# A change to a kernel

A Trainium2 kernel in raw Bass. Each change is traced through the code before it is run; then its result is given, and at the end why.

## The inputs

From the reference program:

~~~python
kernel_name = 'mk_conv_attn_hybrid_d2_conv_nhwc384_0b9d5f'
~~~

The reference program's inputs, by name, type and shape:

~~~text
x: float32 [8, 32, 32, 384]
L0_conv_qkv_w: float32 [384, 1152]
L0_conv_qkv_b: float32 [1152]
L0_conv_proj_w: float32 [384, 384]
L0_conv_proj_b: float32 [384]
L0_conv_rel_pos_h: float32 [63, 64]
L0_conv_rel_pos_w: float32 [63, 64]
L1_attn_Wq: float32 [384, 384]
L1_attn_Wk: float32 [384, 384]
L1_attn_Wv: float32 [384, 384]
L1_attn_Wo: float32 [384, 384]
L1_attn_bo: float32 [384]
L1_ffn_c_fc_1: float32 [1536, 32]
L1_ffn_c_fc_2: float32 [1, 12]
L1_ffn_c_proj_1: float32 [32, 1536]
L1_ffn_c_proj_2: float32 [12, 1]
~~~

## The kernel

This version passes the check below. Parts that the changes do not touch are left out, as marked.

~~~python
from contextlib import ExitStack
import concourse.bass as bass
from concourse import mybir
F32 = mybir.dt.float32
F16 = mybir.dt.float16
BF16 = mybir.dt.bfloat16
ALU = mybir.AluOpType
ACT = mybir.ActivationFunctionType
AX = mybir.AxisListType
P = 128
IMG = 32
T = IMG * IMG
NT = T // P
C = 384
NC_ = C // P
NH = 6
HD = 64
NPAIR = NH // 2
# ... lines 19 to 21 left out
FF = 1536
NF = FF // P
FA, FB = 32, 12
# ... lines 25 to 35 left out
def slot(h):
    return (h % 2) * NPAIR + h // 2
def own(h):
    return slice(0, HD) if h % 2 == 0 else slice(HD, P)
# ... lines 40 to 45 left out
class Mem:
    def xin_hi(self, c, t0, t1):
        return self.xin[:, t0:t1, c * P:(c + 1) * P].bitcast(F16)[:, :, 0:P]
    def xin_lo(self, c, t0, t1):
        return self.xin[:, t0:t1, c * P:(c + 1) * P].bitcast(F16)[:, :, P:2 * P]
def allocate(nc, ctx, m):
    def sb(name, shape, dt):
        return ctx.enter_context(nc.sbuf_tensor(name, shape, dt))
    m.wqkv_hi = [sb(f"wqkv{n}_hi", [P, NC_, 3 * C], F16) for n in range(2)]
    m.wqkv_lo = [sb(f"wqkv{n}_lo", [P, NC_, 3 * C], F16) for n in range(2)]
    m.wo_hi = [sb(f"wo{n}_hi", [P, NC_, C], F16) for n in range(2)]
    m.wo_lo = [sb(f"wo{n}_lo", [P, NC_, C], F16) for n in range(2)]
    m.bqk = sb("bqk", [P, 2 * NPAIR], F32)
    m.bv = sb("bv", [P, C], F32)
    m.bv16 = sb("bv16", [IMG + 1, C], F16)
    m.ones16 = sb("ones16", [IMG + 1, P], F16)
    m.bo = [sb(f"bo{n}", [P, C], F32) for n in range(2)]
    m.rel_hi = sb("rel_hi", [P, 2, NREL], F16)
    m.rel_lo = sb("rel_lo", [P, 2, NREL], F16)
    m.c1 = sb("c1", [3 * FA, FF], F16)
    m.cp = sb("cp", [P, NF, FA], F32)
    m.cf2 = sb("cf2", [P, FB], F32)
    m.f2sum = sb("f2sum", [P, 1], F32)
    m.cp2 = sb("cp2", [P, FB], F32)
    m.spread = sb("spread", [P, FA], F32)
    m.group = sb("group", [P, NC_, C], F32)
    m.ident = sb("ident", [P, P], F32)
# ... lines 73 to 77 left out
    m.xin = sb("xin", [P, NT, C], F32)
    m.x = sb("x", [P, NT, C], F32)
    m.hT = sb("hT", [P, NC_, T], F16)
    m.lT = sb("lT", [P, NC_, T], F16)
    m.o = sb("o", [P, NT, C], F32)
# ... lines 83 to 88 left out
    m.p32 = sb("p32", [P, RING, 2, BANK], F32)
# ... lines 90 to 97 left out
    m.rowt = sb("rowt", [NT, P], F16)
    m.mxp = sb("mxp", [P, 2, 2, NT], F32)
    m.nm = sb("nm", [P, 2, NT], F16)
    m.rs = sb("rs", [P, 2, 4], F32)
    m.ps = ctx.enter_context(nc.psum_tensor("ps", [P, 8, BANK], F32))
class Prologue:
# ... lines 104 to 112 stand in the diff
            self.pieces.append((w0[:, k, :].rearrange("p (a b) -> p a b", a=3), m.wqkv_hi[0][:, k, :].rearrange("p (a b) -> p a b", a=3),
                                m.wqkv_lo[0][:, k, :].rearrange("p (a b) -> p a b", a=3)))
        for i, w in enumerate((d.wq, d.wk, d.wv)):
            self.pieces.append((w.rearrange("(k p) n -> p k n", p=P), m.wqkv_hi[1][:, :, i * C:(i + 1) * C], m.wqkv_lo[1][:, :, i * C:(i + 1) * C]))
        for n, w in enumerate((d.proj_w, d.wo)):
            self.pieces.append((w.rearrange("(k p) n -> p k n", p=P), m.wo_hi[n][:, :, :], m.wo_lo[n][:, :, :]))
# ... lines 119 to 142 stand in the diff
        act.wait_ge(self.loads[i % self.NS], 16 * (i // self.NS + 1))
        self.nc.scalar.activation(hi, self.stage[i % self.NS], ACT.Copy).then_inc(self.s["hi_done"], 1)
    def weight_low(self, dve, i):
        _, hi, lo = self.pieces[i]
        dve.wait_ge(self.s["hi_done"], i + 1)
        self.nc.vector.tensor_tensor(lo, self.stage[i % self.NS], hi, ALU.subtract).then_inc(self.s["lo_done"], 1)
    def scalar(self, act):
        nc, m, d, s, norm, qkv = self.nc, self.m, self.d, self.s, self.norm, self.qkv
        act.dma_start(m.bqk[:, :], d.qkv_b[0:2 * C].rearrange("(m p) -> p m", p=P), allow_slow_non_contiguous=True).then_inc(s["biases_in"], 16)
# ... lines 152 to 180 stand in the diff
        nc.vector.memset(m.qc[0:HD, NPAIR:NH, :], 0.0)
# ... lines 182 to 189 stand in the diff
            if n % 2 == 1:
                dve.wait_ge(norm.s["stats"], norm.s.at("stats", n + 1))
                norm.aggregate(dve, n // 2)
        for i in range(2):
            self.weight_low(dve, i)
        dve.wait_ge(norm.s["mean_mm"], norm.s.at("mean_mm", 1))
        norm.mean_out(dve, 6).then_inc(norm.s["mean_out"], 1)
        dve.wait_ge(norm.s["mean_out"], norm.s.at("mean_out", 1))
        norm.deviations(dve)
        self.weight_low(dve, 2)
        self.weight_low(dve, 3)
        dve.wait_ge(norm.s["var_mm"], norm.s.at("var_mm", 1))
        norm.eps(dve, 7).then_inc(norm.s["var_eps"], 1)
        norm.shifts(dve)
# ... lines 204 to 232 stand in the diff
        def done(name):
            count[name] += 1
            pool.wait_ge(s[name], count[name])
        def fill(ap, value, made="filled"):
            nc.gpsimd.memset(ap, value).then_inc(s[made], 1)
            done(made)
        def carve(ap, op, fill_value, base, pattern, mult, made="filled"):
            nc.gpsimd.affine_select(out=ap, in_=ap, compare_op=op, fill=fill_value, base=base, pattern=pattern, channel_multiplier=mult).then_inc(s[made], 1)
            done(made)
        fill(m.ident[:, :], 0.0)
        carve(m.ident[:, :], ALU.not_equal, 1.0, 0, [[-1, P]], 1, "ident_made")
        fill(m.group[:, :, :], 1.0 / GC)
        for k in range(NC_):
            gk = m.group[:, k, :].rearrange("p (g r) -> p g r", r=GC)
            carve(gk, ALU.is_ge, 0.0, k * P, [[-GC, C // GC], [0, GC]], 1)
        for k in range(NC_):
            gk = m.group[:, k, :].rearrange("p (g r) -> p g r", r=GC)
            carve(gk, ALU.is_ge, 0.0, GC - 1 - k * P, [[GC, C // GC], [0, GC]], -1, "group_made")
# ... lines 251 to 253 left out
        fill(m.bv16[:, :], 0.0, "bv_made")
        fill(m.ones16[:, :], 1.0)
        fill(m.v[:, :, :, HD:HD + 1], 1.0)
        for base_h, sl in ((HD, 0), (0, NPAIR)):
            kh = m.ka0[base_h:base_h + IMG, sl, :].rearrange("p (a b) -> p a b", a=IMG)
            kw = m.ka0[base_h + IMG:base_h + 2 * IMG, sl, :].rearrange("p (a b) -> p a b", a=IMG)
            fill(m.ka0[base_h:base_h + HD, sl, :], 0.0)
            carve(kh, ALU.not_equal, 1.0, 0, [[-1, IMG], [0, IMG]], 1)
            carve(kw, ALU.not_equal, 1.0, 0, [[0, IMG], [-1, IMG]], 1, "filled" if sl == 0 else "ka_made")
# ... lines 263 to 272 left out
        for j in range(4):
            carve(m.spread[j * FA:(j + 1) * FA, :], ALU.not_equal, 1.0, 0, [[-1, FA]], 1, "filled" if j < 3 else "made")
        for i in range(NPAIR):
            pool.wait_ge(qkv.s["lo"], qkv.s.at("lo", 2 * i + 2))
            for parity in range(2):
                qkv.turn(pool, 1, i, parity)
        pool.wait_ge(qkv.s["turned_lo"], qkv.s.at("turned_lo", NH))
        pool.wait_ge(s["biases_in"], 16 * 6)
# ... lines 281 to 315 stand in the diff
        self.each, self.image = each, 0
    def of(self, image):
        view = Counters.__new__(Counters)
        view.handles, view.each, view.image = self.handles, self.each, image
        return view
    def __getitem__(self, name):
        return self.handles[name]
    def at(self, name, n):
        return self.image * self.each[name] + n
def flat(ap):
    return ap.rearrange("p a b -> p (a b)")
def tiles(ap):
    return ap.rearrange("p (t q) -> p t q", q=P)
class Norm:
    COUNTS = dict(transposed=6, copied=6, stats=6, agg=3, mean_mm=1, mean_out=1, dev=2, dev2=1, var_mm=1, var_eps=1, rstd=1, shift=1,
                  normed=6, hi=6, lo=6)
# ... lines 332 to 338 stand in the diff
    def transposes(self, pe, n, bank):
        c, hf = n // 2, n % 2
        for t in range(4 * hf, 4 * hf + 4):
            mm = self.nc.tensor.transpose(self.m.ps[:, bank, (t % 4) * P:(t % 4 + 1) * P], self.m.xin[:, t, c * P:(c + 1) * P], self.m.ident[:, :])
        return mm
    def copy(self, act, n, bank):
        self.nc.scalar.activation(self.unit(n), tiles(self.m.ps[:, bank, :]), ACT.Copy).then_inc(self.s["copied"], 1)
    def stats(self, dve, n, bank):
        return self.nc.vector.bn_stats(self.m.gstats[:, n % 2, :], self.m.ps[:, bank, :])
# ... lines 348 to 350 left out
    def average(self, pe, bank, value):
        for i in range(NC_):
            near = [k for k in range(NC_) if abs(k - i) <= 1]
            for k in near:
                mm = self.nc.tensor.matmul(self.m.ps[:, bank, i:i + 1], self.m.group[:, k, i * P:(i + 1) * P], value(k),
                                           start=(k == near[0]), stop=(k == near[-1]))
        return mm
    def means(self, pe, bank):
        pe.wait_ge(self.s["agg"], self.s.at("agg", NC_))
        return self.average(pe, bank, lambda k: self.m.gmv[:, k, 0:1])
    def mean_out(self, dve, bank):
        return self.nc.vector.tensor_copy(self.mean_g, self.m.ps[:, bank, 0:NC_])
    def deviations(self, dve):
        nc, s, m = self.nc, self.s, self.m
        nc.vector.tensor_tensor(self.dev, m.gmv[:, :, 0], self.mean_g, ALU.subtract).then_inc(s["dev"], 1)
# ... lines 366 to 369 left out
    def variances(self, pe, bank):
        pe.wait_ge(self.s["dev2"], self.s.at("dev2", 1))
        return self.average(pe, bank, lambda k: self.tvar[:, k:k + 1])
    def eps(self, dve, bank):
        return self.nc.vector.tensor_scalar(self.veps, self.m.ps[:, bank, 0:NC_], 1e-5, None, ALU.add)
    def root(self, pool):
        self.nc.gpsimd.tensor_tensor(self.rstd, self.veps, self.m.minus_half[:, 0:NC_], ALU.pow).then_inc(self.s["rstd"], 1)
    def shifts(self, dve):
        dve.wait_ge(self.s["rstd"], self.s.at("rstd", 1))
        self.nc.vector.scalar_tensor_tensor(self.shift, self.mean_g, -1.0, self.rstd, ALU.mult, ALU.mult).then_inc(self.s["shift"], 1)
    def normalise(self, act, n):
        c, s = n // 2, self.s
        if n == 0:
# ... lines 383 to 410 stand in the diff
    def low_dve(self, dve, n):
        self.subtract(dve, self.nc.vector, n, "lo_dve")
    def subtract(self, eng, engine, n, name):
# ... lines 414 to 420 stand in the diff
            self.low_wait(pe, n)
class Projections:
    COUNTS = (dict(mm=6, hi=12, lo=12, turned_hi=6, turned_lo=6, rel_mm=4, rel_hi=16, rel_lo=16, v_mm=8, v32=8, v_lo=8), dict(mm=6, hi=12, lo=12, v_mm=8, v32=8, v_lo=8))
    def __init__(self, nc, m, layer, s):
        self.nc, self.m, self.layer, self.s = nc, m, layer, s
        self.wh, self.wl = m.wqkv_hi[layer], m.wqkv_lo[layer]
        self.ka = m.ka0 if layer == 0 else m.qb
        self.order = (0, 1, 2, 3, 4, 5) if layer == 0 else (0, 3, 1, 4, 2, 5)
        self.bank = (6, 4, 2, 4, 2, 4) if layer == 0 else (0, 2, 4, 6, 0, 2)
        self.before = (0, 0, 0, 4, 6, 8) if layer == 0 else (0, 0, 0, 0, 2, 4)
    def high(self, k, t0, t1):
        return self.m.xin_hi(k, t0, t1) if self.layer == 0 else self.m.hT[:, k, t0 * P:t1 * P]
    def low(self, k, t0, t1):
        return self.m.xin_lo(k, t0, t1) if self.layer == 0 else self.m.lT[:, k, t0 * P:t1 * P]
    def out2(self, i):
        return flat(self.m.ps[:, self.bank[i]:self.bank[i] + 2, :])
    def pair_products(self, pe, i, input_ready=None, part=(0, 2 * 3 * NC_), channel_ready=None):
        nc, m, s = self.nc, self.m, self.s
        if self.before[i] and part[0] == 0:
            pe.wait_ge(s["lo"], s.at("lo", self.before[i]))
# ... lines 441 to 445 left out
        for n, j in order[part[0]:part[1]]:
# ... lines 447 to 451 left out
            mm = nc.tensor.matmul(m.ps[:, self.bank[i] + j, :], w[:, k, self.order[i] * P:(self.order[i] + 1) * P], x(k, 4 * j, 4 * j + 4),
# ... lines 453 to 459 left out
    def pair_high(self, act, i, heads=(0, 1)):
        nc, m, s = self.nc, self.m, self.s
        act.wait_ge(s["mm"], s.at("mm", i + 1))
        f = self.order[i]
        for e in heads:
            h = 2 * (f % NPAIR) + e
            dst = m.qa if f < NPAIR else self.ka
            if self.layer == 0:
                nc.scalar.activation(dst[own(h), slot(h), :], self.out2(i)[own(h), :], ACT.Identity, bias=m.bqk[own(h), f:f + 1]).then_inc(s["hi"], 1)
            else:
                nc.scalar.activation(dst[own(h), slot(h), :], self.out2(i)[own(h), :], ACT.Copy).then_inc(s["hi"], 1)
    def pair_low(self, dve, i, heads=(0, 1)):
        nc, m, s, layer = self.nc, self.m, self.s, self.layer
        f = self.order[i]
        for e in heads:
            h = 2 * (f % NPAIR) + e
            is_q = f < NPAIR
            src = m.qa if is_q else self.ka
            if layer == 0:
                dst = m.qb[own(h), slot(h), :] if is_q else m.kc[own(h), slot(h), :]
            else:
                dst = m.qa[other(h), slot(h), :] if is_q else m.kc[own(h), slot(h), :]
            dve.wait_ge(s["hi"], s.at("hi", 2 * i + e + 1))
            if layer == 0:
                last = nc.vector.scalar_tensor_tensor(dst, self.out2(i)[own(h), :], m.bqk[own(h), f:f + 1], src[own(h), slot(h), :],
                                                      ALU.add, ALU.subtract)
            else:
                last = nc.vector.tensor_tensor(dst, self.out2(i)[own(h), :], src[own(h), slot(h), :], ALU.subtract)
            if is_q:
                last = nc.vector.tensor_copy(m.qc[own(h), slot(h), :], src[own(h), slot(h), :])
            elif layer == 1:
                last = nc.vector.tensor_copy(self.ka[other(h), slot(h), :], src[own(h), slot(h), :])
            last.then_inc(s["lo"], 1)
    def turned(self, part, p, parity):
        src, dst = ((self.m.qa, self.m.hT), (self.m.qb, self.m.lT))[part]
        rows = own(parity)
        return (dst[rows, p, :].rearrange("p (w h) -> p w h", w=IMG),
                src[rows, parity * NPAIR + p, :].rearrange("p (h w) -> p w h", h=IMG))
    def turn(self, pool, part, p, parity):
        dst, src = self.turned(part, p, parity)
        self.nc.gpsimd.tensor_scalar(dst, src, 1.0, 0.0, ALU.mult, ALU.add).then_inc(self.s[("turned_hi", "turned_lo")[part]], 1)
# ... lines 501 to 510 left out
    def rel_out(self, n):
        return self.m.ps[:, 2 * (1 - n % 2):2 * (1 - n % 2) + 2, :].rearrange("p k (i c) -> p (k i) c", c=P)[:, :, 0:NPAIR * IMG]
    def rel_products(self, pe, n):
# ... lines 514 to 516 left out
        if n == 0:
            pe.wait_ge(s["turned_hi"], s.at("turned_hi", NH))
            pe.wait_ge(s["turned_lo"], s.at("turned_lo", NH))
        for i in range(8):
# ... lines 521 to 523 left out
            for k, (r, q, turned) in enumerate(terms):
                for parity, axis in ((0, 0), (1, 0), (0, 1), (1, 1)):
                    rows = own(parity)
# ... lines 527 to 531 left out
        mm.then_inc(s["rel_mm"], 1)
    def rel_views(self, r, buf):
        n, parity, axis = r // 4, r // 2 % 2, r % 2
        b = self.rel_base(parity, axis)
        src = self.rel_out(n)[b:b + IMG, :, :].rearrange("p i (s w) -> p i s w", s=NPAIR)
# ... lines 537 to 540 left out
    def rel_high(self, act, r):
        act.wait_ge(self.s["rel_mm"], self.s.at("rel_mm", r // 4 + 1))
        src, dst = self.rel_views(r, self.m.qa)
        self.nc.scalar.activation(dst, src, ACT.Copy).then_inc(self.s["rel_hi"], 1)
    def rel_low(self, dve, r):
        dve.wait_ge(self.s["rel_hi"], self.s.at("rel_hi", r + 1))
        src, hi = self.rel_views(r, self.m.qa)
        _, lo = self.rel_views(r, self.m.qb)
        self.nc.vector.tensor_tensor(lo, src, hi, ALU.subtract).then_inc(self.s["rel_lo"], 1)
# ... lines 550 to 562 left out
    def v_high(self, act, t):
# ... lines 564 to 566 left out
        nc.scalar.activation(m.o[:, t, :], m.ps[:, 6 + t % 2, 0:C], ACT.Copy).then_inc(s["v32"], 1)
    def v_low(self, pool, t):
        pool.wait_ge(self.s["v32"], self.s.at("v32", t + 1))
        self.nc.gpsimd.tensor_tensor(self.m.v[:, t, :, HD + 1:VW], self.m.o[:, t, :].rearrange("p (h d) -> p h d", d=HD), self.m.v[:, t, :, 0:HD],
                                     ALU.subtract).then_inc(self.s["v_lo"], 1)
def flat_tile(ap):
    return ap if len(ap.shape) == 2 else ap.rearrange("p t q -> p (t q)")
class Attention:
# ... lines 575 to 578 left out
    def __init__(self, nc, m, layer, s, proj, norm=None, next_in=None):
# ... lines 580 to 594 left out
        self.prologue = [("max", 0, n) for n in range(self.NTL)]
# ... lines 596 to 640 left out
    def cols(self, i):
        hf, _, q0 = self.groups[i % self.NG]
# ... lines 643 to 649 left out
    def bank(self, u):
        return self.banks[self.index[u]]
    def use(self, pe, u):
# ... lines 653 to 655 left out
        bank = self.bank(u)
        if u[0] == "max":
            _, h, n = u
# ... lines 659 to 665 left out
        elif u[0] == "row":
            _, h = u
# ... lines 668 to 677 left out
        else:
            _, c, hf = u
# ... lines 680 to 686 left out
        hf, kt0, q0 = self.groups[g]
# ... lines 688 to 711 left out
        hf, kt0, q0 = self.groups[g]
# ... lines 713 to 757 left out
    def high_part(self, eng, i, copy, sem):
# ... lines 759 to 762 left out
        copy(m.ph[:, i % RING, :, 0:w], m.p32[:, i % RING, :, 0:w]).then_inc(sem, 1)
    def ot_high(self, act, u):
        _, c, hf = u
        act.wait_ge(self.s["use"], self.s.at("use", self.index[u] + 1))
        self.nc.scalar.activation(self.m.hT[:, c, hf * BANK:(hf + 1) * BANK], self.m.ps[:, self.bank(u), :], ACT.Copy).then_inc(self.s["ot_hi"], 1)
    def scalar(self, act):
        nc, m, s = self.nc, self.m, self.s
        for i in range(self.N):
# ... lines 771 to 774 left out
            nc.scalar.activation(m.p32[:, i % RING, :, 0:w], m.ps[:, 2 * (i % 2):2 * (i % 2) + 2, 0:w], ACT.Exp, scale=SCALE).then_inc(s["exp"], 1)
# ... lines 776 to 790 left out
    def release(self, dve, u):
        nc, m, s, r = self.nc, self.m, self.s, self.index[u]
        bank = self.bank(u)
        if u[0] == "max":
            _, h, n = u
            qt, kh, w = self.tiles[n]
            dve.wait_ge(s["use"], s.at("use", r + 1))
            nc.vector.reduce_max(m.mxp[:, h % 2, kh, qt:qt + 1], m.ps[:, bank, 0:w], AX.X).then_inc(s["free"], 1)
            if n == self.NTL - 1:
                self.combine(dve, h)
        elif u[0] == "row":
            _, h = u
# ... lines 803 to 805 left out
            nc.vector.tensor_copy(m.rowt[:, :], m.ps[0:NT, bank, 0:P // 2].bitcast(F16)).then_inc(s["free"], 1)
        elif u[0] == "unit":
            n = u[1]
            dve.wait_ge(self.norm_.s["copied"], self.norm_.s.at("copied", n + 1))
            self.norm_.stats(dve, n, bank).then_inc(s["free"], 1)
# ... lines 811 to 813 left out
        elif u[0] == "mean":
            dve.wait_ge(s["use"], s.at("use", r + 1))
            self.norm_.mean_out(dve, bank).then_inc(s["free"], 1)
            dve.wait_ge(s["free"], s.at("free", r + 1))
            self.norm_.deviations(dve)
        elif u[0] == "variance":
            dve.wait_ge(s["use"], s.at("use", r + 1))
            self.norm_.eps(dve, bank).then_inc(s["free"], 1)
            self.norm_.shifts(dve)
        else:
            _, c, hf = u
            dve.wait_ge(s["ot_hi"], s.at("ot_hi", 2 * c + hf + 1))
            half = slice(hf * BANK, (hf + 1) * BANK)
            nc.vector.tensor_tensor(m.lT[:, c, half], m.ps[:, bank, :], m.hT[:, c, half], ALU.subtract).then_inc(s["free"], 1)
    def combine(self, dve, h):
        nc, m, s, both = self.nc, self.m, self.s, self.both
# ... lines 830 to 833 left out
    def low_part(self, eng, engine, i, sem):
# ... lines 835 to 838 left out
        engine.tensor_tensor(m.pl[:, i % RING, :, 0:w], m.p32[:, i % RING, :, 0:w], m.ph[:, i % RING, :, 0:w], ALU.subtract).then_inc(sem, 1)
# ... lines 840 to 842 left out
        hf = self.groups[g][0]
# ... lines 844 to 882 left out
    def row_in(self, sp, h):
        m = self.m
        sp.wait_ge(self.s["free"], self.s.at("free", self.index[("row", h)] + 1))
        sp.dma_start(m.qc[mrow(h):mrow(h) + 1, slot(h), :].rearrange("p (a b) -> p a b", a=NT), m.rowt[:, :]).then_inc(self.s["row"], 16)
    def outputs_ready(self, eng, c, hf):
        eng.wait_ge(self.s["free"], self.s.at("free", self.index[("ot", c, hf)] + 1))
class OutProjection:
# ... lines 890 to 893 left out
    def bias(self, pool, t):
# ... lines 895 to 928 left out
    def add(self, dve, t):
# ... lines 930 to 933 left out
        nc.vector.tensor_tensor(m.x[:, t, :], m.ps[:, self.BANKS[t], 0:C], m.x[:, t, :], ALU.add).then_inc(s["added"], 1)
# ... lines 935 to 944 left out
    def root(self, pool, hf):
        t = slice(4 * hf, 4 * hf + 4)
        pool.wait_ge(self.s["eps"], self.s.at("eps", hf + 1))
        self.nc.gpsimd.tensor_tensor(self.m.ln[:, 1, t], self.m.ln[:, 0, t], self.m.minus_half[:, t], ALU.pow).then_inc(self.s["rstd"], 1)
    def shift(self, dve, hf):
        t = slice(4 * hf, 4 * hf + 4)
        dve.wait_ge(self.s["rstd"], self.s.at("rstd", hf + 1))
        self.nc.vector.scalar_tensor_tensor(self.m.ln[:, 2, t], self.m.mv[:, t, 0], -1.0, self.m.ln[:, 1, t], ALU.mult, ALU.mult).then_inc(self.s["shift"], 1)
    def norm(self, act, t, dst):
        act.wait_ge(self.s["shift"], self.s.at("shift", t // 4 + 1))
        self.nc.scalar.activation(dst[:, t, :], self.m.x[:, t, :], ACT.Identity, scale=self.m.ln[:, 1, t:t + 1],
                                  bias=self.m.ln[:, 2, t:t + 1]).then_inc(self.s["normed"], 1)
# ... lines 957 to 970 left out
        for hf in range(2):
            self.root(pool, hf)
class LayerNorm:
# ... lines 974 to 986 left out
    def high(self, act, hf, c):
        act.wait_ge(self.s["transposed"], self.s.at("transposed", 3 * hf + c + 1))
        self.nc.scalar.activation(self.m.hT[:, c, hf * BANK:(hf + 1) * BANK], self.m.ps[:, self.BANKS[hf][c], :], ACT.Copy).then_inc(self.s["hi"], 1)
# ... lines 990 to 998 left out
    def low(self, dve, hf, c):
        half = slice(hf * BANK, (hf + 1) * BANK)
        dve.wait_ge(self.s["hi"], self.s.at("hi", 3 * hf + c + 1))
        self.nc.vector.tensor_tensor(self.m.lT[:, c, half], self.m.ps[:, self.BANKS[hf][c], :], self.m.hT[:, c, half], ALU.subtract).then_inc(self.s["lo"], 1)
    def vector(self, dve):
        for hf in range(2):
            for c in range(NC_):
                self.low(dve, hf, c)
    def ready(self, pe, j, k):
        pe.wait_ge(self.s["lo"], self.s.at("lo", 3 * j + k + 1))
class FeedForward:
# ... lines 1010 to 1019 left out
    def scale(self, pool, t):
        pool.wait_ge(self.proj.s["added"], self.proj.s.at("added", t + 1))
        self.nc.gpsimd.tensor_tensor(self.scaled[:, t, :].rearrange("p (a b) -> p a b", b=FB), self.m.x[:, t, :].rearrange("p (a b) -> p a b", b=FB),
                                     self.m.cf2[:, :].unsqueeze(1).broadcast_to([P, FA, FB]), ALU.mult).then_inc(self.s["scaled"], 1)
    def sum(self, dve, t):
        dve.wait_ge(self.s["scaled"], self.s.at("scaled", t + 1))
        self.nc.vector.reduce_sum(self.x2[:, t, :], self.scaled[:, t, :].rearrange("p (a b) -> p a b", b=FB), AX.X).then_inc(self.s["summed"], 1)
    def norm(self, dve, hf):
# ... lines 1028 to 1030 left out
        dve.wait_ge(self.proj.s["shift"], self.proj.s.at("shift", hf + 1))
        nc.vector.tensor_scalar(m.ln[:, 2, half], m.ln[:, 2, half], m.f2sum[:, 0:1], None, ALU.mult).then_inc(s["offset"], 1)
# ... lines 1033 to 1057 left out
    def x2_high(self, act, hf):
        half = slice(hf * BANK, (hf + 1) * BANK)
        act.wait_ge(self.s["x2_t"], self.s.at("x2_t", hf + 1))
        for r in (0, 2):
            self.nc.scalar.activation(self.stack[r * FA:(r + 1) * FA, half], self.m.ps[0:FA, hf, :], ACT.Copy).then_inc(self.s["x2_hi"], 1)
    def x2_low(self, dve, hf):
        half = slice(hf * BANK, (hf + 1) * BANK)
        dve.wait_ge(self.s["x2_hi"], self.s.at("x2_hi", 2 * (hf + 1)))
        self.nc.vector.tensor_tensor(self.stack[FA:2 * FA, half], self.m.ps[0:FA, hf, :], self.stack[0:FA, half], ALU.subtract).then_inc(self.s["x2_lo"], 1)
    def up(self, pe, i):
        m, s = self.m, self.s
        hf, f = i // self.PAIRS, 2 * (i % self.PAIRS)
# ... lines 1070 to 1077 left out
    def gelu(self, act, i):
# ... lines 1079 to 1081 left out
        self.nc.scalar.activation(self.m.p32[:, i % self.NHID, :, :], self.m.ps[:, 0:2, :], ACT.Gelu).then_inc(self.s["act"], 1)
    def down(self, pe, n):
        m, s = self.m, self.s
        hf, f = 2 * n // self.PAIRS, 4 * n % NF
        pe.wait_ge(s["act"], s.at("act", 2 * n + 2))
        for q in range(4):
            mm = self.nc.tensor.matmul(m.ps[q * FA:(q + 1) * FA, 6 + hf, :], m.cp[:, f + q, :], m.p32[:, (2 * n + q // 2) % self.NHID, q % 2, :],
                                       start=(f == 0), stop=(f == NF - 4), skip_group_check=True)
# ... lines 1090 to 1093 left out
    def spread(self, pe, hf):
# ... lines 1095 to 1097 left out
        for t in range(4 * hf, 4 * hf + 4):
            mm = self.nc.tensor.matmul(self.m.ps[:, self.BANKS[hf], t % 4 * FA:(t % 4 + 1) * FA], self.o2[:, t * P:(t + 1) * P], self.m.spread[:, :], start=True, stop=True)
        mm.then_inc(self.s["spread"], 1)
    def widened(self, n):
        buf = self.m.ph if n % 2 == 0 else self.m.pl
        return flat(buf[:, 2:4, :, :].rearrange("p r a b -> p r (a b)")).bitcast(F32)[:, 0:2 * C].rearrange("p (t a b) -> p t a b", t=2, b=FB)
    def widen(self, dve, n):
        hf, t = n // 2, 2 * (n % 2)
# ... lines 1106 to 1108 left out
        y = self.m.ps[:, self.BANKS[hf], t * FA:(t + 2) * FA].rearrange("p (t a) -> p t a", a=FA)
        self.nc.vector.tensor_tensor(self.widened(n), y.unsqueeze(3).broadcast_to([P, 2, FA, FB]),
                                     self.m.cp2[:, :].unsqueeze(1).unsqueeze(1).broadcast_to([P, 2, FA, FB]), ALU.mult).then_inc(self.s["widened"], 1)
# ... lines 1112 to 1115 left out
    def store(self, sp, out_ap, stored):
        for hf in range(2):
            t = slice(4 * hf, 4 * hf + 4)
            sp.wait_ge(self.s["added"], self.s.at("added", 4 * (hf + 1)))
            sp.dma_start(out_ap[:, t, :], self.m.x[:, t, :]).then_inc(stored, 16)
# ... lines 1121 to 1124 left out
def build(nc, x, qkv_w, qkv_b, proj_w, proj_b, rel_h, rel_w, wq, wk, wv, wo, bo, c_fc_1, c_fc_2, c_proj_1, c_proj_2, out):
    d = Dram()
    d.qkv_w, d.qkv_b, d.proj_w, d.proj_b, d.rel_h, d.rel_w = qkv_w, qkv_b, proj_w, proj_b, rel_h, rel_w
    d.wq, d.wk, d.wv, d.wo, d.bo = wq, wk, wv, wo, bo
    d.c_fc_1, d.c_fc_2, d.c_proj_1, d.c_proj_2 = c_fc_1, c_fc_2, c_proj_1, c_proj_2
    images = x.shape[0]
    d.x_tiles = x.rearrange("b h w c -> b (h w) c").rearrange("b (t p) c -> b p t c", p=P)
    out_tiles = out.rearrange("b h w c -> b (h w) c").rearrange("b (t p) c -> b p t c", p=P)
    with ExitStack() as ctx:
# ... lines 1134 to 1140 left out
        qkv0_s, qkv1_s = (Counters(nc, ctx, f"qkv{n}", **Projections.COUNTS[n]) for n in range(2))
        attn0_s, attn1_s = (Counters(nc, ctx, f"attn{n}", **Attention.COUNTS[n]) for n in range(2))
        proj0_s, proj1_s = (Counters(nc, ctx, f"proj{n}", **OutProjection.COUNTS) for n in range(2))
        ln_s = Counters(nc, ctx, "ln", **LayerNorm.COUNTS)
        ff_s = Counters(nc, ctx, "ff", **FeedForward.COUNTS)
        work = []
        for b in range(images):
# ... lines 1148 to 1153 stand in the diff
            w.attn0 = Attention(nc, m, 0, attn0_s.of(b), w.qkv0, w.next.norm if w.next else None, next_in)
            w.proj0 = OutProjection(nc, m, 0, proj0_s.of(b), w.attn0, x_in)
            w.ln = LayerNorm(nc, m, ln_s.of(b), w.proj0)
            w.qkv1 = Projections(nc, m, 1, qkv1_s.of(b))
            w.attn1 = Attention(nc, m, 1, attn1_s.of(b), w.qkv1)
# ... lines 1159 to 1165 stand in the diff
        EACH = 6 * NC_
        FILL = (0, 6, 6, 6, 6, 6, 6, 6, 6, 6, 0, 0)
        HIGHS = (0, 1, 4, 5, 7, 8, 10, 11)
        SPREADS = (7, 8, 9, 10)
        def tensor(pe, w, before):
            qkv0, attn0, proj0, ln, qkv1, attn1, proj1, ff = w.qkv0, w.attn0, w.proj0, w.ln, w.qkv1, w.attn1, w.proj1, w.ff
            for t in range(NT - 1):
# ... lines 1173 to 1185 stand in the diff
            def beside_row():
                qkv0.v_products(pe, NT - 1)
                pe.wait_ge(qkv0.s["rel_lo"], qkv0.s.at("rel_lo", RELS))
            attn0.tensor(pe, proj0.between(pe), beside_row)
            proj0.rest(pe)
            ln.tensor(pe, 0)
            qkv1.pair_products(pe, 0, ln.ready, (0, EACH // 2))
            ln.tensor(pe, 1)
            qkv1.pair_products(pe, 1, ln.ready, (0, EACH // 2))
            for i in range(2):
                qkv1.pair_products(pe, i, ln.ready, (EACH // 2, EACH))
# ... lines 1197 to 1206 left out
            if w.next:
                norm, after = w.next.norm, w.next.qkv0
# ... lines 1209 to 1223 left out
                    after.fill(pe, 3 * EACH + sum(FILL[:i]), 3 * EACH + sum(FILL[:i + 1]))
                if i >= 2 and i % 2 == 0:
                    ff.down(pe, i // 2 - 1)
                if i == 8:
                    ff.spread(pe, 0)
            ff.spread(pe, 1)
        def scalar(act, w):
# ... lines 1231 to 1237 stand in the diff
            ln.scalar(act)
            for i in range(PAIRS):
                qkv1.pair_high(act, i)
            for t in range(NT):
                qkv1.v_high(act, t)
            attn1.scalar(act)
            if w.next:
                w.next.qkv0.pair_high(act, 0)
            ff.x2_high(act, 0)
            ff.x2_high(act, 1)
            if w.next:
                w.next.qkv0.pair_high(act, 1)
            for i in range(2 * ff.PAIRS):
                ff.gelu(act, i)
                if i in HIGHS and w.next:
                    n = HIGHS.index(i)
                    w.next.qkv0.pair_high(act, 2 + n // 2, (n % 2,))
        def vector(dve, w):
            qkv0, attn0, proj0, ln, qkv1, attn1, ff = w.qkv0, w.attn0, w.proj0, w.ln, w.qkv1, w.attn1, w.ff
            for r in REL_ORDER[:-2]:
                qkv0.rel_low(dve, r)
            for u in attn0.prologue:
                attn0.release(dve, u)
            def after_row():
                for r in REL_ORDER[-2:]:
                    qkv0.rel_low(dve, r)
# ... lines 1264 to 1266 left out
            for i in range(PAIRS):
                qkv1.pair_low(dve, i)
            for u in attn1.prologue:
# ... lines 1270 to 1272 left out
            def low(i, heads=(0, 1)):
                if w.next:
                    w.next.qkv0.pair_low(dve, i, heads)
# ... lines 1276 to 1290 left out
        def gpsimd(pool, w):
            qkv0, attn0, proj0, qkv1, attn1, proj1, ff = w.qkv0, w.attn0, w.proj0, w.qkv1, w.attn1, w.proj1, w.ff
            for t in range(NT):
                qkv0.v_low(pool, t)
# ... lines 1295 to 1297 left out
            proj1.bias(pool, slice(0, NT))
# ... lines 1299 to 1301 left out
            for t in range(NT):
                ff.scale(pool, t)
# ... lines 1304 to 1306 left out
            if w.next:
                w.next.qkv0.turn_all(pool)
            for n in range(4):
                ff.add(pool, n)
        def sync(sp, b, w):
            sp.wait_ge(stored, (b + 1) * STORES)
            sp.dma_start(m.x[:, :, :], d.x_tiles[b]).then_inc(x_in, 16)
            w.attn0.row_in(sp, 0)
            if w.next:
                sp.wait_ge(w.qkv0.s["v_mm"], w.qkv0.s.at("v_mm", NT))
                sp.dma_start(m.xin[:, :, :], d.x_tiles[b + 1]).then_inc(next_in, 16)
# ... lines 1318 to 1322 left out
        with nc.Block() as block:
            @block.tensor
            def _(pe):
# ... lines 1326 to 1329 left out
            def _(act):
# ... lines 1331 to 1334 left out
            def _(dve):
# ... lines 1336 to 1339 left out
            def _(pool):
# ... lines 1341 to 1344 left out
            def _(sp):
# ... lines 1346 to 1348 left out
                sp.wait_ge(stored, (images + 1) * STORES)
# ... lines 1350 to 1366 left out
~~~

## The check

Each version is built for the chip and then run in the instruction-level simulator with its race detector on. The run must end, and the outputs must be finite and agree with the reference within bounds. A version can fail by a data race, a semaphore race, a deadlock, NaN or inf, wrong values, a read of memory that it has not written, or a refusal by the build. The simulator fills memory that was never written with NaN and refuses most reads of bytes that still belong to an earlier tile.

## Change 1, to the kernel above

~~~diff
--- before.py
+++ after.py
@@ -104,9 +104,8 @@
     NS = 5
     def __init__(self, nc, ctx, m, d, norm, qkv, stored):
         self.nc, self.m, self.d, self.norm, self.qkv, self.stored = nc, m, d, norm, qkv, stored
-        self.stage = [m.o[:, 0:3, :], m.o[:, 3:6, :],
-                      m.p32[:, 0:2, :, :].rearrange("p a b c -> p (a b c)")[:, 0:3 * C].rearrange("p (a b) -> p a b", a=3),
-                      m.x[:, 0:3, :], m.x[:, 3:6, :]]
+        held = m.p32[:, :, :, :].rearrange("p a b c -> p (a b c)")[:, 0:9 * C].rearrange("p (n a b) -> p n a b", n=3, a=3)
+        self.stage = [held[:, 0], held[:, 1], held[:, 2], m.x[:, 0:3, :], m.x[:, 3:6, :]]
         self.pieces = []
         w0 = d.qkv_w.rearrange("(k p) n -> p k n", p=P)
         for k in range(NC_):
@@ -119,24 +118,25 @@
         self.rel2 = m.ph[:, 0, :, :].rearrange("p a b -> p (a b)").bitcast(F32)[0:NREL, 0:4 * HD].rearrange("p (a b) -> p a b", a=4)
         self.anti = m.ph[:, 1, :, :].rearrange("p a b -> p (a b)").bitcast(F32)[0:NREL, 0:NREL]
         self.c1in = m.pl[:, 0, :, :].rearrange("p a b -> p (a b)").bitcast(F32)[:, 0:NF * FA].rearrange("p (a b) -> p a b", a=NF)
-        self.cpin = m.p32[0:FA, 2:4, :, :].rearrange("p a b c -> p (a b c)")[:, 0:FF]
+        self.cpin = m.o[0:FA, 0:4, :].rearrange("p a b -> p (a b)")
         self.relf = m.pl[:, 1, :, :].rearrange("p a b -> p (a b)").bitcast(F32)[:, 0:2 * NREL].rearrange("p (a b) -> p a b", a=2)
         self.loads = [ctx.enter_context(nc.semaphore(f"const_load{i}")) for i in range(self.NS)]
         names = ("ffn_in", "first_in", "rel_in", "biases_in", "hi_done", "lo_done", "ident_made", "group_made", "anti_made", "bv_made", "ka_made", "made",
-                 "filled", "zeroed", "cp_mm", "cp_out", "c1_mm", "c1_hi", "c1_lo", "rel_mm", "rel_out", "rel_hi", "bias_hi", "const_dve")
+                 "filled", "zeroed", "cp_mm", "cp_out", "c1_mm", "c1_hi", "c1_lo", "rel_mm", "rel_out", "rel_hi", "bias_hi", "bias_lo", "const_dve")
         self.s = {n: ctx.enter_context(nc.semaphore(f"const_{n}")) for n in names}
     def sync(self, sp):
         d, s = self.d, self.s
         sp.sem_inc(self.stored, STORES)
+        sp.dma_start(self.m.xin[:, :, :], d.x_tiles[0]).then_inc(s["first_in"], 16)
+        sp.dma_start(self.cpin, d.c_proj_1).then_inc(s["ffn_in"], 16)
         sp.dma_start(self.c1in, d.c_fc_1.rearrange("(i p) a -> p i a", p=P)).then_inc(s["ffn_in"], 16)
-        sp.dma_start(self.cpin, d.c_proj_1).then_inc(s["ffn_in"], 16)
-        sp.dma_start(self.m.xin[:, :, :], d.x_tiles[0]).then_inc(s["first_in"], 16)
-        for i, r in enumerate((d.rel_h, d.rel_h, d.rel_w, d.rel_w)):
-            sp.dma_start(self.rel2[:, i, :], r).then_inc(s["rel_in"], 16)
         for i, (src, _, _) in enumerate(self.pieces):
             if i >= self.NS:
                 sp.wait_ge(s["lo_done"], i - self.NS + 1)
             sp.dma_start(self.stage[i % self.NS], src).then_inc(self.loads[i % self.NS], 16)
+            if i == NC_ - 1:
+                for j, r in enumerate((d.rel_h, d.rel_h, d.rel_w, d.rel_w)):
+                    sp.dma_start(self.rel2[:, j, :], r).then_inc(s["rel_in"], 16)
         sp.wait_ge(s["lo_done"], len(self.pieces))
     def weight_high(self, act, i):
         _, hi, _ = self.pieces[i]
@@ -152,29 +152,29 @@
         for dst, src in ((m.bv, d.qkv_b[2 * C:3 * C]), (m.bo[0], d.proj_b), (m.bo[1], d.bo),
                          (m.cf2, d.c_fc_2.rearrange("a b -> (a b)")), (m.cp2, d.c_proj_2.rearrange("a b -> (a b)"))):
             act.dma_start(dst[:, :], src.partition_broadcast(P)).then_inc(s["biases_in"], 16)
-        act.wait_ge(s["cp_mm"], NF)
-        nc.scalar.activation(m.cp[:, :, :], m.ps[:, 4, 0:NF * FA].rearrange("p (a b) -> p a b", a=NF), ACT.Copy).then_inc(s["cp_out"], 1)
-        act.wait_ge(s["c1_mm"], NF)
-        for r in range(2):
-            nc.scalar.activation(m.c1[r * FA:(r + 1) * FA, :], m.ps[0:FA, 1:4, :].rearrange("p a b -> p (a b)"), ACT.Copy).then_inc(s["c1_hi"], 1)
         for n in range(2 * NC_):
             act.wait_ge(norm.s["transposed"], norm.s.at("transposed", n + 1))
             norm.copy(act, n, n)
+        act.wait_ge(s["cp_mm"], NF)
+        nc.scalar.activation(m.cp[:, :, :], m.ps[:, 7, 0:NF * FA].rearrange("p (a b) -> p a b", a=NF), ACT.Copy).then_inc(s["cp_out"], 1)
         for i in range(self.NS):
             self.weight_high(act, i)
         for n in range(2 * NC_):
             norm.high(act, n)
+        act.wait_ge(s["c1_mm"], NF)
+        for r in range(2):
+            nc.scalar.activation(m.c1[r * FA:(r + 1) * FA, :], m.ps[0:FA, 1:4, :].rearrange("p a b -> p (a b)"), ACT.Copy).then_inc(s["c1_hi"], 1)
         act.wait_ge(s["biases_in"], 16 * 6)
         for i in range(2 * NPAIR):
-            if self.NS + i < len(self.pieces):
-                self.weight_high(act, self.NS + i)
             qkv.pair_high(act, i)
             if i < NPAIR:
                 for parity in range(2):
-                    act.wait_ge(qkv.s["hi"], qkv.s.at("hi", 2 * i + parity + 1))
-                    dst, src = qkv.turned(0, i, parity)
-                    nc.scalar.activation(dst, src, ACT.Copy).then_inc(qkv.s["turned_hi"], 1)
-        act.wait_ge(s["lo_done"], len(self.pieces))
+                    dst, _ = qkv.turned(0, i, parity)
+                    rows = own(parity)
+                    nc.scalar.activation(dst, qkv.out2(i)[rows, :].rearrange("p (h w) -> p w h", w=IMG), ACT.Identity,
+                                         bias=m.bqk[rows, i:i + 1]).then_inc(qkv.s["turned_hi"], 1)
+        for i in range(self.NS, len(self.pieces)):
+            self.weight_high(act, i)
     def vector(self, dve):
         nc, m, s, norm, qkv = self.nc, self.m, self.s, self.norm, self.qkv
         nc.vector.memset(m.kc[0:HD, NPAIR:NH, :], 0.0).then_inc(s["zeroed"], 1)
@@ -182,8 +182,6 @@
         nc.vector.memset(m.kc[HD:HD + 1, 0:NPAIR, :], MSCALE)
         dve.wait_ge(s["zeroed"], 1)
         nc.vector.memset(m.kc[0:1, NPAIR:NH, :], MSCALE)
-        dve.wait_ge(s["c1_hi"], 2)
-        nc.vector.tensor_tensor(m.c1[2 * FA:3 * FA, :], m.ps[0:FA, 1:4, :].rearrange("p a b -> p (a b)"), m.c1[0:FA, :], ALU.subtract).then_inc(s["c1_lo"], 1)
         for n in range(2 * NC_):
             dve.wait_ge(norm.s["copied"], norm.s.at("copied", n + 1))
             norm.stats(dve, n, n).then_inc(norm.s["stats"], 1)
@@ -204,29 +202,33 @@
         dve.wait_ge(norm.s["shift"], norm.s.at("shift", 1))
         for n in range(2 * NC_):
             norm.normalise_dve(dve, n)
-            if n % 2 == 1:
-                norm.low_dve(dve, n)
+            if n == 3:
+                norm.low_dve(dve, 1)
+        norm.low_dve(dve, 3)
+        norm.low_dve(dve, 5)
         dve.wait_ge(s["rel_mm"], 2)
         nc.vector.tensor_scalar(self.relf, m.ps[:, 5, 0:2 * NREL].rearrange("p (a b) -> p a b", a=2), 1.0 / SCALE, None, ALU.mult).then_inc(s["rel_out"], 1)
         dve.wait_ge(s["rel_out"], 1)
         nc.vector.tensor_copy(m.rel_hi[:, :, :], self.relf).then_inc(s["rel_hi"], 1)
         dve.wait_ge(s["rel_hi"], 1)
         nc.vector.tensor_tensor(m.rel_lo[:, :, :], self.relf, m.rel_hi[:, :, :], ALU.subtract)
+        dve.wait_ge(s["c1_hi"], 2)
+        nc.vector.tensor_tensor(m.c1[2 * FA:3 * FA, :], m.ps[0:FA, 1:4, :].rearrange("p a b -> p (a b)"), m.c1[0:FA, :], ALU.subtract).then_inc(s["c1_lo"], 1)
         dve.wait_ge(s["biases_in"], 16 * 6)
+        dve.wait_ge(s["bv_made"], 1)
+        nc.vector.tensor_copy(m.bv16[0:1, :], m.bv[0:1, :])
+        nc.vector.tensor_copy(m.bv16[IMG:IMG + 1, :], m.bv[IMG:IMG + 1, :]).then_inc(s["bias_hi"], 1)
+        dve.wait_ge(s["bias_hi"], 1)
+        nc.vector.tensor_tensor(m.bv16[IMG:IMG + 1, :], m.bv[IMG:IMG + 1, :], m.bv16[IMG:IMG + 1, :], ALU.subtract).then_inc(s["bias_lo"], 1)
         for i in range(2 * NPAIR):
-            if 4 + i < len(self.pieces):
-                self.weight_low(dve, 4 + i)
             qkv.pair_low(dve, i)
         dve.wait_ge(s["ka_made"], 1)
         for h in (0, 1):
             for p in (1, 2):
                 nc.vector.tensor_copy(m.ka0[other(h), slot(h) + p, :], m.ka0[other(h), slot(h), :])
-        nc.vector.reduce_sum(m.f2sum[:, :], m.cf2[:, :], AX.X)
-        dve.wait_ge(s["bv_made"], 1)
-        nc.vector.tensor_copy(m.bv16[0:1, :], m.bv[0:1, :])
-        nc.vector.tensor_copy(m.bv16[IMG:IMG + 1, :], m.bv[IMG:IMG + 1, :]).then_inc(s["bias_hi"], 1)
-        dve.wait_ge(s["bias_hi"], 1)
-        nc.vector.tensor_tensor(m.bv16[IMG:IMG + 1, :], m.bv[IMG:IMG + 1, :], m.bv16[IMG:IMG + 1, :], ALU.subtract).then_inc(s["const_dve"], 1)
+        nc.vector.reduce_sum(m.f2sum[:, :], m.cf2[:, :], AX.X).then_inc(s["const_dve"], 1)
+        for i in range(4, len(self.pieces)):
+            self.weight_low(dve, i)
     def gpsimd(self, pool):
         nc, m, s, norm, qkv = self.nc, self.m, self.s, self.norm, self.qkv
         count = dict.fromkeys(("filled", "ident_made", "group_made", "anti_made", "bv_made", "ka_made", "made"), 0)
@@ -281,35 +283,37 @@
     def tensor(self, pe):
         nc, m, s, norm, qkv = self.nc, self.m, self.s, self.norm, self.qkv
         pe.wait_ge(s["ident_made"], 1)
+        pe.wait_ge(s["first_in"], 16)
+        for n in range(2 * NC_):
+            norm.transposes(pe, n, n).then_inc(norm.s["transposed"], 1)
         pe.wait_ge(s["ffn_in"], 32)
         for i in range(NF):
-            nc.tensor.transpose(m.ps[:, 4, i * FA:(i + 1) * FA], self.cpin[:, i * P:(i + 1) * P], m.ident[0:FA, 0:FA]).then_inc(s["cp_mm"], 1)
-        for i in range(NF):
-            nc.tensor.transpose(m.ps[0:FA, 1 + i // 4, (i % 4) * P:(i % 4 + 1) * P], self.c1in[:, i, :], m.ident[:, :]).then_inc(s["c1_mm"], 1)
-        pe.wait_ge(s["first_in"], 16)
-        for n in range(2 * NC_):
-            if n == 1:
-                pe.wait_ge(s["c1_lo"], 1)
-                pe.wait_ge(s["c1_hi"], 2)
-            if n == 4:
-                pe.wait_ge(s["cp_out"], 1)
-            norm.transposes(pe, n, n).then_inc(norm.s["transposed"], 1)
+            nc.tensor.transpose(m.ps[:, 7, i * FA:(i + 1) * FA], self.cpin[:, i * P:(i + 1) * P], m.ident[0:FA, 0:FA]).then_inc(s["cp_mm"], 1)
         pe.wait_ge(s["group_made"], NC_)
         norm.means(pe, 6).then_inc(norm.s["mean_mm"], 1)
+        pe.wait_ge(s["cp_out"], 1)
         norm.variances(pe, 7).then_inc(norm.s["var_mm"], 1)
         pe.wait_ge(s["anti_made"], 1)
         pe.wait_ge(s["rel_in"], 64)
         for i in range(2):
             nc.tensor.matmul(m.ps[:, 5, i * NREL:(i + 1) * NREL], self.rel2[:, 2 * i:2 * i + 2, :].rearrange("p a b -> p (a b)"), self.anti,
                              start=True, stop=True).then_inc(s["rel_mm"], 1)
+        for i in range(NF):
+            nc.tensor.transpose(m.ps[0:FA, 1 + i // 4, (i % 4) * P:(i % 4 + 1) * P], self.c1in[:, i, :], m.ident[:, :]).then_inc(s["c1_mm"], 1)
         pe.wait_ge(s["lo_done"], NC_)
         for i in range(2 * NPAIR):
             if i == 1:
                 pe.wait_ge(s["rel_out"], 1)
+            if i == 2:
+                pe.wait_ge(s["c1_lo"], 1)
+            if i >= 4:
+                pe.wait_ge(qkv.s["turned_hi"], 2 * (i - 2))
             qkv.pair_products(pe, i, channel_ready=norm.ready if i == 0 else None)
-        pe.wait_ge(s["lo_done"], len(self.pieces))
+        pe.wait_ge(s["bias_lo"], 1)
         pe.wait_ge(s["made"], 1)
-        pe.wait_ge(s["const_dve"], 1)
+    def ready(self, pe):
+        pe.wait_ge(self.s["lo_done"], len(self.pieces))
+        pe.wait_ge(self.s["const_dve"], 1)
 class Counters:
     def __init__(self, nc, ctx, prefix, **each):
         self.handles = {n: ctx.enter_context(nc.semaphore(f"{prefix}_{n}")) for n in each}
@@ -332,7 +336,8 @@
     def __init__(self, nc, m, s):
         self.nc, self.m, self.s = nc, m, s
         self.mean_g, self.dev, self.tvar, self.veps, self.rstd, self.shift = (m.small[:, i, 0:NC_] for i in range(6))
-        self.temp = [buf[:, NC_ - 1, :].bitcast(F32) for buf in (m.hT, m.lT)]
+    def held(self, n):
+        return (self.m.hT, self.m.lT)[n % 2][:, NC_ - 1, :].bitcast(F32)
     def unit(self, n):
         c, hf = n // 2, n % 2
         return self.m.xin[:, 4 * hf:4 * hf + 4, c * P:(c + 1) * P]
@@ -383,28 +388,28 @@
             act.wait_ge(s["shift"], s.at("shift", 1))
         if n >= 2:
             act.wait_ge(s["lo"], s.at("lo", n - 1))
-        self.nc.scalar.activation(tiles(self.temp[n % 2]), self.unit(n), ACT.Identity, scale=self.rstd[:, c:c + 1],
+        self.nc.scalar.activation(tiles(self.held(n)), self.unit(n), ACT.Identity, scale=self.rstd[:, c:c + 1],
                                   bias=self.shift[:, c:c + 1]).then_inc(s["normed"], 1)
     def high(self, act, n):
         c, hf = n // 2, n % 2
         act.wait_ge(self.s["normed"], self.s.at("normed", n + 1))
-        self.nc.scalar.activation(self.m.xin_hi(c, 4 * hf, 4 * hf + 4), tiles(self.temp[n % 2]), ACT.Copy).then_inc(self.s["hi"], 1)
+        self.nc.scalar.activation(self.m.xin_hi(c, 4 * hf, 4 * hf + 4), tiles(self.held(n)), ACT.Copy).then_inc(self.s["hi"], 1)
     def low(self, pool, n):
         c, hf = n // 2, n % 2
         half = slice(4 * hf, 4 * hf + 4)
         pool.wait_ge(self.s["hi"], self.s.at("hi", n + 1))
-        self.nc.gpsimd.tensor_tensor(self.m.xin_lo(c, 4 * hf, 4 * hf + 4), tiles(self.temp[n % 2]), self.m.xin_hi(c, 4 * hf, 4 * hf + 4),
+        self.nc.gpsimd.tensor_tensor(self.m.xin_lo(c, 4 * hf, 4 * hf + 4), tiles(self.held(n)), self.m.xin_hi(c, 4 * hf, 4 * hf + 4),
                                      ALU.subtract).then_inc(self.s["lo"], 1)
 class FirstNorm(Norm):
     COUNTS = dict(Norm.COUNTS, lo=3, lo_dve=3)
+    def held(self, n):
+        return (self.m.hT, self.m.lT)[n % 2][:, n // 2, :].bitcast(F32)
     def low_wait(self, eng, n):
         name = "lo" if n % 2 == 0 else "lo_dve"
         eng.wait_ge(self.s[name], self.s.at(name, n // 2 + 1))
     def normalise_dve(self, dve, n):
         c = n // 2
-        if n >= 2:
-            self.low_wait(dve, n - 2)
-        self.nc.vector.tensor_scalar(tiles(self.temp[n % 2]), self.unit(n), self.rstd[:, c:c + 1], self.shift[:, c:c + 1],
+        self.nc.vector.tensor_scalar(tiles(self.held(n)), self.unit(n), self.rstd[:, c:c + 1], self.shift[:, c:c + 1],
                                      ALU.mult, ALU.add).then_inc(self.s["normed"], 1)
     def low(self, pool, n):
         self.subtract(pool, self.nc.gpsimd, n, "lo")
@@ -414,7 +419,7 @@
         c, hf = n // 2, n % 2
         half = slice(4 * hf, 4 * hf + 4)
         eng.wait_ge(self.s["hi"], self.s.at("hi", n + 1))
-        engine.tensor_tensor(self.m.xin_lo(c, 4 * hf, 4 * hf + 4), tiles(self.temp[n % 2]), self.m.xin_hi(c, 4 * hf, 4 * hf + 4),
+        engine.tensor_tensor(self.m.xin_lo(c, 4 * hf, 4 * hf + 4), tiles(self.held(n)), self.m.xin_hi(c, 4 * hf, 4 * hf + 4),
                              ALU.subtract).then_inc(self.s[name], 1)
     def ready(self, pe, c):
         for n in (2 * c, 2 * c + 1):
@@ -1148,6 +1153,9 @@
             w = Image()
             w.norm = Norm(nc, m, norm_s.of(b - 1)) if b else FirstNorm(nc, m, first_s)
             w.qkv0 = Projections(nc, m, 0, qkv0_s.of(b))
+            if b == 0:
+                w.qkv0.bank, w.qkv0.before = (6, 4, 2, 0, 4, 2), (0, 0, 0, 0, 4, 6)
+            w.with_v = ((0,), (1,), (2,), (3,), (), (), (), ()) if b else ((), (), (0,), (1,), (2,), (3,), (), ())
             work.append(w)
         for b, w in enumerate(work):
             w.next = work[b + 1] if b + 1 < images else None
@@ -1159,7 +1167,6 @@
             w.proj1 = OutProjection(nc, m, 1, proj1_s.of(b), w.attn1)
             w.ff = FeedForward(nc, m, ff_s.of(b), w.proj1)
         prologue = Prologue(nc, ctx, m, d, work[0].norm, work[0].qkv0, stored)
-        WITH_V = ((0,), (1,), (2,), (3,), (), (), (), ())
         REL_ORDER = list(range(16))
         RELS = 16
         PAIRS = 2 * NPAIR
@@ -1173,13 +1180,15 @@
                 if before and t == 0:
                     pe.wait_ge(before.ff.s["widened"], before.ff.s.at("widened", 2))
                 qkv0.v_products(pe, t)
-                for n in WITH_V[t]:
+                for n in w.with_v[t]:
                     if n == 0:
                         pe.wait_ge(qkv0.s["lo"], qkv0.s.at("lo", 2 * PAIRS))
                     if before and n == 1:
                         pe.wait_ge(before.ff.s["widened"], before.ff.s.at("widened", 4))
                     qkv0.rel_products(pe, n)
-                if t == 5:
+                if t == 6 and not before:
+                    prologue.ready(pe)
+                if t == 6:
                     pe.wait_ge(qkv0.s["rel_lo"], qkv0.s.at("rel_lo", RELS - 2))
                 for u in attn0.prologue_part(t):
                     attn0.use(pe, u)
@@ -1231,7 +1240,7 @@
             qkv0, attn0, ln, qkv1, attn1, ff = w.qkv0, w.attn0, w.ln, w.qkv1, w.attn1, w.ff
             for t in range(NT):
                 qkv0.v_high(act, t)
-                for n in WITH_V[t]:
+                for n in w.with_v[t]:
                     for r in range(4 * n, 4 * n + 4):
                         qkv0.rel_high(act, r)
             attn0.scalar(act)
~~~

### Trace

1. Hunks in order.
- Staging: three slots now lie in `p32` (`held`), two stay in `m.x`. `cpin` moves to `m.o[0:FA, 0:4]`, `bias_lo` is new, and DMA order on `sync` changes.
- ACT: `norm.copy` comes before the `cp` copy (bank 7) and the c1 copies (banks 1 to 3). The `turned` copies now read PSUM `out2(i)`. `weight_high` 5 to 7 go last, and the final `lo_done` wait is gone.
- DVE: the c1 subtract, bias split and `weight_low` 4 to 7 move, and low parts are regrouped.
- PE: image transposes go first, cp uses bank 7, new waits on `c1_lo` and `turned_hi` appear, and `ready` is split off.
- `held(n)` gives FirstNorm six buffers in `hT`/`lT`.
- First-image `bank`/`before`, `with_v`, and the `rel_lo` wait moved from t==5 to t==6.

2. Shapes. `held` takes 9*384 = 3456 floats. `p32` has RING*2*BANK, and the old `p32[0:FA, 2:4]` shows RING is at least 4, so 4096 floats exist. `held[:, 0]` is [P, 3, 384], like the pieces. `cpin` is 4*384 = 1536 = FF columns. One channel of `hT` holds 1024 F16, which is 512 F32, or four tiles of 128. All fit.

3. Staging reuse. There are 3+3+2 = 8 pieces and NS = 5. Piece 5 waits for `lo_done` 1, piece 6 for 2, piece 7 for 3. DVE issues `weight_low` 0 to 3 before the projections, so these loads start without the late parts. ACT `weight_high(5)` waits for `loads[0]` at 32, which is met. Does `v_high`, writing `m.o`, overtake a weight read? No slot lies in `m.o` now. `cpin` was read by the PE before ACT passed `act.wait_ge(s["cp_mm"], NF)`. The image load into `m.x` by SP comes after `sp.wait_ge(s["lo_done"], len(self.pieces))`. `p32` is first rewritten by the attention exps, after `prologue.ready(pe)` at t = 6 unless an earlier exp exists in unseen lines. Closed on the printed lines.

4. Early PSUM. Transposes n = 0..5 fill banks 0 to 5. cp uses bank 7, means bank 6. `pe.wait_ge(s["cp_out"], 1)` stands before the variances in bank 7. The rel matmul in bank 5 and c1 in banks 1 to 3 follow `means`, which waits for `agg` 3. Aggregation follows stats, and stats follow `copied`, so all readers of banks 0 to 5 have finished. No overwrite is found.

5. Deadlock in the start-up? ACT copies six units, waits for `cp_mm` (PE needs only `ffn_in` and the transposes), then runs weight highs 0 to 4. DVE `weight_low` 0 and 1 wait for `hi_done`, then `mean_mm`. PE means need `agg` and `group_made`. DVE normalises 0 to 3, and `low_dve(1)` waits for `hi` 2, which ACT reaches from `normed` 2. Next come normalises 4 and 5, then lows 3 and 5. ACT then takes c1 after the highs, PE has issued c1 after rel, and DVE takes `rel_mm` before `c1_hi`. No cycle appears.

6. `held(n)` lifetimes. Old code waited for low n-2 before rewriting a temporary. The six buffers are now distinct: n = 0,2,4 are `hT` channels 0..2 and n = 1,3,5 are `lT` channels 0..2. The next writers are the `turned` copies: ACT into `hT` after `mm` 1, pool into `lT` after `lo`. PE issues product 0 with `channel_ready=norm.ready`, which waits for both low parts of each channel. Every low read is finished by then. Closed.

7. Projection banks for image 0: (6, 4, 2, 0, 4, 2), two banks each.
- i=0 takes 6,7 after mean and eps have been read (implied by the low parts).
- i=1 takes 4,5 after `rel_out`.
- i=2 takes 2,3 after `c1_lo`, and i=3 takes 0,1 later still.
- i=4 reuses 4,5: `before` gives `lo` 4 (i=1), and `turned_hi` 2*(4-2) = 4 covers the ACT reads of i=1.
- i=5 reuses 2,3: `lo` 6 and `turned_hi` 6, both i=2.
Matmul writes over unread results are ruled out.

8. Readers of one product against each other. `pair_high` runs rows 0:64 then 64:128. `pair_low` waits per head: `dve.wait_ge(s["hi"], s.at("hi", 2 * i + e + 1))`. With `hi` = 1, DVE reads rows 0:64 of banks 6,7 while ACT reads rows 64:128: different quadrants. Next on ACT now stands `nc.scalar.activation(dst, qkv.out2(i)[rows, :]...` with rows 0:64. Does anything hold it until DVE has left those rows? ACT waits on no `lo`; the wait on `hi` is removed and would not have covered DVE anyway.

9. Timing for i = 0. By the Trainium skill's VectorE page a 1024-element fp32 PSUM pass takes about (120+1024)/0.96, near 1190 ns. ACT's e=1 pass is about (172+1024)/1.2, near 1000 ns. ACT thus starts rows 0:64 while DVE may still read them. DVE's e=1 pass, after its `qc` copy, then meets ACT's parity 1 pass on rows 64:128. The overlap covers both banks and two quadrants, and recurs for i = 1 and 2.

10. Is a read beside a read harmless? The Trainium skill's PSUM page says two engines on one bank and quadrant collide, ScalarE read with VectorE read included, with wrong data for the readers. The old code read `qa` in SBUF here. Printed neighbours also keep such readers apart: stats wait for `copied`, the c1 subtract waits for `c1_hi` 2, and `x2_low` waits for both `x2_hi`. The new read lacks that order. The finding stands, provided the detector counts two readers.

11. Bias path. `bv_made` and `biases_in` are awaited before the split, and `bias_lo` comes from the last subtract, before PE's `v_products`. `rel_lo` is written earlier on DVE than that increment. `const_dve` follows the `ka0` copies and gates PE in `prologue.ready`. Closed.

12. Rel schedule. For image 0, n = 0..3 fall on t = 2..5. ACT uses the same `w.with_v`. n=0 waits for `lo` 12 and `turned_hi`/`turned_lo` 6, then writes banks 2,3; n=1 writes 0,1. The `rel_lo` wait is now at t = 6. If `prologue_part(5)` is not empty, it would read rows not yet written; its lines are left out, so this stays open.

13. Ranking. No deadlock, shape fault or unwritten read was found. The unordered ACT and DVE reads of `out2(i)`, i = 0..2, come first and overlap by the timing estimate; no printed wait separates them. The doubt is whether the check reports two readers. The forecast is a PSUM bank conflict, with a pass as the close alternative.

Verdict before the run: it fails with a data race (chance of passing: 46 in 100).

### Result

The version failed with a data race.

~~~text
PsumBankConflict: PSUM bank conflict (core 0): DVE READ(ps) and the earlier Activation READ(ps) both use PSUM bank 6, partitions 0-31, and nothing orders them: the earlier instruction is Activation instruction #29 and engine DVE is only synchronized with Activation instructions through #27.
Prior Instruction I-33944 : ACT Activation out=[dt.float16@hT_set:[[3072, 64], [1, 1024]]] in=[dt.float32@ps_set+3072:[[4096, 64], [1, 32], [32, 32]], dt.float32@bqk_set:[[6, 64], [1, 1]], 1, 0] func=ActivationFunctionType.Identity  update:S[qkv0_turned_hi]++1
Current Instruction I-38853 : DVE TensorScalarPtr wait:S[qkv0_hi]>=1 out=[dt.float16@qb_set:[[6144, 64], [1, 1024]]] in=[dt.float32@ps_set+3072:[[4096, 64], [1, 1024]], dt.float32@bqk_set:[[6, 64], [1, 1]], dt.float16@qa_set:[[6144, 64], [1, 1024]]] op0=AluOpType.add reverse0=False op1=AluOpType.subtract reverse1=False apply_transpose=False is_tensor_scalar_addr=False is_scalar_tensor_tensor=True is_tensor_tensor_scan=False negate_second_output=False 
~~~

## Trying a fix

Steps 8 to 10 of the trace found this fault. Activation #29 is the parity 0 turned copy of `out2(0)`, updating `qkv0_turned_hi`; the DVE `pair_low` read waits only for `qkv0_hi` 1, covering Activation through #27. Both read bank 6, partitions 0-31. Each turned copy must wait for its head's `lo`, for all three pairs.

~~~diff
--- before.py
+++ after.py
@@ -170,4 +170,5 @@
             if i < NPAIR:
                 for parity in range(2):
+                    act.wait_ge(qkv.s["lo"], qkv.s.at("lo", 2 * i + parity + 1))
                     dst, _ = qkv.turned(0, i, parity)
                     rows = own(parity)
~~~

DVE raises `lo` after its read of the same 64 rows, so each turned copy now follows it; the next pair's DVE reads wait for a later `hi`, which ACT raises after both copies. No cycle appears: DVE needs only `hi`, already raised, and PE needs `turned_hi` only from product 4. The risk is a hidden second fault, above all in left-out `prologue_part(5)` after the `rel_lo` wait moved. A pass is still more likely. Chance of passing: 80 in 100.

The patched version failed with a data race.

~~~text
RaceCondition: Single-core race (core 0)
READ(qa) without proper synchronization with prior op WRITE(qa) which is Activation instruction #67, but this READ is only synchronized with Activation instructions through #63.
Prior Instruction I-34011 : ACT Activation wait:S[qkv0_rel_mm]>=3 out=[dt.float16@qa_set+589840:[[6144, 32], [32, 96], [1, 8]]] in=[dt.float32@ps_set+394240:[[4096, 32], [1, 96], [128, 8]], 0, 1, 0] func=ActivationFunctionType.Copy  update:S[qkv0_rel_hi]++1
Current Instruction I-701 :  PE Matmult out=[dt.float32@ps_set+2048:[[4096, 128], [1, 512]]] in=[dt.float16@ka0_set:[[6144, 128], [1, 512]], dt.float16@qa_set:[[6144, 128], [1, 128]]] start_tensor_calc=True stop_tensor_calc=True tile_size=(128, 128) tile_position=(0, 0)  update:S[attn0_use]++1
~~~

### A second try, on top of the first

The first fault is gone: its PSUM conflict no longer shows, and the run reaches a race that it hid. Activation #67 waits for `qkv0_rel_mm` 3, so it is a `rel_high` of n = 2, which `with_v` places at t = 4; it writes `qa` from partition 96. The PE product updates `attn0_use`, reads all 128 partitions of `qa` and is ordered only through #63. That number likely ends the highs of n = 1, so the product likely belongs to left-out `prologue_part(5)`. The change moved the `rel_lo` wait to t = 6, behind that part, and moved n = 3 to t = 5. A repair can require `rel_lo` 14 after the n = 3 products and before that part. Restoring t == 5 does so for every image; the later rel schedule and `prologue.ready` at t = 6 stay.

~~~diff
--- before.py
+++ after.py
@@ -1190,5 +1190,5 @@
                 if t == 6 and not before:
                     prologue.ready(pe)
-                if t == 6:
+                if t == 5:
                     pe.wait_ge(qkv0.s["rel_lo"], qkv0.s.at("rel_lo", RELS - 2))
                 for u in attn0.prologue_part(t):
~~~

At t = 5 PE issues the n = 3 products before it waits, so ACT and DVE can reach `rel_lo` 14 without `prologue.ready`, and no cycle appears. The wait covers every even-head row of `qa`, which the head 0 maxima read; entries 14 and 15 belong to odd heads and keep the `RELS` wait. Head 0 needs none of the `ka0` copies behind `const_dve`. A further fault in left-out lines remains possible, yet a pass is likelier. Chance of passing: 84 in 100.

The patched version passed the check.

The pass confirms both waits together. The `lo` wait was also run by itself, and the PSUM conflict no longer showed. The patched version was not run on a chip. The patch cures both faults. The `lo` wait orders slightly more than the two reads need, because `pair_low` raises `lo` on its `qc` copy; it gives up the overlap of each turned copy with that work. The change's move of the `rel_lo` wait is undone. Where the tries said likely, they guessed at left-out lines.

## Why change 1 failed

The first rule is in the message and on the Trainium skill's PSUM page: two engines may not use one bank and 32-partition quadrant at once, reads against reads included. Before the change the turned copy took its source from `qa` in SBUF, so ACT read these PSUM rows once, before `hi`.

The second rule is read after write. A PE product may read `qa` only when the ACT writes of those rows are ordered before it. The wait for `rel_lo` 14 at `t == 5` gave that order, since `rel_low` waits for the matching `rel_hi`.

A chip would be harmed wherever the PSUM reads overlap: that page measures ScalarE read with VectorE read as raising an error and returning mostly wrong data. In the second fault a product could take `qa` before ACT wrote it. Neither was run on a chip.

The trace in hindsight. Step 8 decided the first run: `hi` at 1 releases DVE, and nothing holds the ACT copy of rows 0:64. Step 10 supplied the rule that two readers collide, and the result settles the doubt of steps 10 and 13: the check counts two readers.

Step 12 had the second fault in view and left it open. The second run shows a PE product reading `qa` too early, and the pass with the wait back at `t == 5` bears out that `prologue_part(5)` is not empty. That question deserved a place in the ranking of step 13.

Recounted: (120+1024)/0.96 is about 1192 ns and (172+1024)/1.2 about 997 ns. Eight pieces, `lo` 12 and the `turned_hi` waits of 4 and 6 agree with the code. The overlap times of step 9 remain estimates, and its recurrence for i = 1 and 2 follows from the same loop but was not shown by a message.

In the patched version `prologue.ready(pe)` stays at t = 6, behind the first maxima. That fits the code: the `ka0` copies before `const_dve` fill slots after the first of each parity, and the maxima of `self.prologue` are for head 0, in slot 0.

To carry over. When a copy is changed to read a PSUM result instead of its SBUF copy, check that every access by another engine to the same bank and quadrant, reads included, is ordered with the new read by a semaphore that the earlier of the two accesses, or later work ordered after it, raises. When a wait moves to a later loop step, check every read and write that it stood in front of.
